# A change to a kernel

A Trainium2 kernel in raw Bass. Each change is traced through the code before it is run; then its result is given, and at the end why.

## The inputs

From the reference program:

~~~python
kernel_name = 'mk_flamingo_gated_d2_seqx_r4_8abd23'
~~~

The reference program's inputs, by name, type and shape:

~~~text
x: float32 [4, 1024, 256]
ctx_1024: float32 [4, 77, 256]
mask_BxS2_bk0: bool [4, 77]
g_xattn: float32 [2]
g_ffn: float32 [2]
L0_xattn_Wq: float32 [256, 256]
L0_xattn_bq: float32 [256]
L0_xattn_Wk: float32 [256, 256]
L0_xattn_bk: float32 [256]
L0_xattn_Wv: float32 [256, 256]
L0_xattn_bv: float32 [256]
L0_xattn_Wo: float32 [256, 256]
L0_xattn_bo: float32 [256]
L0_ffn_router_weight: float32 [8, 256]
L0_ffn_gate_up_proj: float32 [8, 256, 256]
L0_ffn_down_proj: float32 [8, 256, 128]
L0_ffn_shared_gate_w: float32 [512, 256]
L0_ffn_shared_up_w: float32 [512, 256]
L0_ffn_shared_down_w: float32 [256, 512]
L0_ffn_shared_expert_gate_w: float32 [1, 256]
L1_xattn_W_Q: float32 [256, 1024]
L1_xattn_W_K: float32 [256, 1024]
L1_xattn_W_V: float32 [256, 1024]
L1_xattn_W_O: float32 [1024, 256]
L1_ffn_gate_w: float32 [32, 256]
L1_ffn_w_gate_up: float32 [32, 256, 256]
L1_ffn_w_down: float32 [32, 128, 256]
L1_ffn_shared_w_gate_up: float32 [256, 256]
L1_ffn_shared_w_down: float32 [128, 256]
~~~

## The kernel

This version passes the check below. Parts that the changes do not touch are left out, as marked.

~~~python
from contextlib import ExitStack
import numpy as np
import concourse.bass as bass
from concourse import mybir
ALU = mybir.AluOpType
ACT = mybir.ActivationFunctionType
AX = mybir.AxisListType
F32 = mybir.dt.float32
BF16 = mybir.dt.bfloat16
I32 = mybir.dt.int32
F32R = mybir.dt.float32r
P = 128
B, L, D = 4, 1024, 256
S = 77
T = B * L
TILES = T // P
CHUNK = 512
CT = CHUNK // P
CHUNKS = T // CHUNK
KD = D // P
BS = B * S
TOPK = 13
WROW = L + S - 1
E0, UNITS = 8, 12
# ... lines 25 to 27 left out
BLOCKS = T * K0 // (2 * P) + E0 - 1
PAD0 = E0 * REGION0
R0 = E0 + 2
# ... lines 31 to 42 left out
def want(eng, sem, value):
    if isinstance(value, int) and value <= 0:
        return
    eng.wait_ge(sem, value)
# ... lines 47 to 52 left out
class Chain:
    def __init__(self, eng, sem, passed):
        self.passed = passed
        self.eng, self.sem, self.base, self.i, self.local = eng, sem, 0, None, 0
# ... lines 57 to 63 left out
    def mark(self, ins):
        ins.then_inc(self.sem, 1)
        if self.i is None:
            self.base += 1
            return self.base
        self.local += 1
        return self.per * self.i + (self.base + self.local)
# ... lines 71 to 74 left out
def build(nc, io):
    root = ExitStack()
    with root:
        def sem(name):
            return root.enter_context(nc.semaphore(name))
        def sb(name, shape, dt=F32, at=root):
            return at.enter_context(nc.sbuf_tensor(name, shape, dt))
        bank = root.enter_context(nc.psum_tensor("bank", [P, 8, 512], F32))
        x = sb("x_res", [P, TILES, D])
        ident = sb("ident", [P, P])
# ... lines 85 to 87 left out
        onerow = sb("onerow", [1, P], BF16)
        early = root.enter_context(ExitStack())
# ... lines 90 to 96 stand in the diff
        rstd = sb("rstd", [P, 2, CT], at=early)
# ... lines 98 to 105 left out
        w_d = nc.dram_tensor("w_d", (B, WROW), F32, kind="Internal").ap()
# ... lines 107 to 118 left out
        def ln_stats_job(dve, q, c, par):
            wait_apart(dve, ln_xn, 4 * (q - 1), passed)
            tile0 = c * CT
            for t in range(CT):
                dve.bn_stats(bst[:, par, t, :], x[:, bass.ds(tile0 + t, 1), :]).then_inc(ln_bst, 1)
# ... lines 124 to 131 left out
        def ln_norm_job(dve, q, c, par):
# ... lines 133 to 135 left out
            for t in range(CT):
                dve.tensor_scalar(xn[:, par, t, :], x[:, bass.ds(tile0 + t, 1), :], mv[:, par, t, 0:1],
                                  rstd[:, par, t:t + 1], ALU.subtract, ALU.mult).then_inc(ln_xn, 1)
# ... lines 139 to 145 left out
        def ln_evict_job(act, q, par):
            act.wait_ge(ln_T, q + 1)
            for k in range(KD):
                act.activation(xnT[:, par, k, :], bank[:, k, :], ACT.Copy).then_inc(ln_xT, 1)
        one = ExitStack()
        with one:
# ... lines 152 to 155 left out
            wqT0 = sb("wqT0", [P, KD, D], at=one)
            wv0 = sb("wv0", [P, KD, D], at=one)
            wo0 = sb("wo0", [P, KD, D], at=one)
            bias0 = sb("bias0", [P, 3, KD], at=one)
            kT0 = sb("kT0", [P, KD, BS], at=one)
# ... lines 161 to 166 stand in the diff
            sumU = sb("sumU", [P, 8, B], at=one)
            difV = sb("difV", [P, 8, B], at=one)
            htab = sb("htab", [P, 8, CHUNK], at=one)
            urow = sb("urow", [B, L + 1], at=one)
            even = sb("even", [B, L], at=one)
# ... lines 172 to 193 left out
            fold_out, vwo_mm, vwo_out = sem("fold_out"), sem("vwo_mm"), sem("vwo_out")
            s_mm, s_out, s_stored = sem("s_mm"), sem("s_out"), [sem("s_stored0"), sem("s_stored1")]
            skew_in, uv_mm, uv_out = [sem("skew_in0"), sem("skew_in1")], sem("uv_mm"), sem("uv_out")
            h_mm, ex_ready, nm_ready, w_ready, w_stored = (sem("h_mm"), sem("ex_ready"), sem("nm_ready"),
                                                           sem("w_ready"), sem("w_stored"))
            w1_in = [sem(f"w1_in{i}") for i in range(NH)]
            kv1_mm, k1_out, v1_out = sem("kv1_mm"), sem("k1_out"), sem("v1_out")
            f1_mm, f1_out = sem("fold1_mm"), sem("fold1_out")
# ... lines 202 to 207 stand in the diff
                def _(sp):
# ... lines 209 to 213 left out
                    for b in range(B):
                        sp.dma_start(vwo0[S:S + 1, b, :], io["bo0"].rearrange("(a n) -> a n", a=1)).then_inc(bo_in, 16)
# ... lines 216 to 222 left out
                    for c in range(CHUNKS):
                        b, half = c // 2, c % 2
                        sp.wait_ge(s_out, c + 1)
                        for copy in range(2):
                            sp.dma_start(st_d[b, :, copy * L + half * CHUNK:copy * L + (half + 1) * CHUNK],
                                         sT[:, half, :]).then_inc(s_stored[half], 16)
# ... lines 229 to 236 left out
                    sp.wait_ge(w_ready, 2)
                    sp.dma_start(w_d, wrow[:]).then_inc(w_stored, 16)
                    sp.wait_ge(w_stored, 16)
                @block.gpsimd
                def _(pool):
                    pool.memset(ident[:], 0.0).then_inc(ident_zero, 1)
# ... lines 243 to 269 left out
                def _(act):
# ... lines 271 to 319 left out
                    def keys_values(m):
# ... lines 321 to 324 left out
                        act.activation(vT1[:, m % 2, :], bank[:, 5, 0:BS], ACT.Copy).then_inc(v1_out, 1)
# ... lines 326 to 349 left out
                    for m in range(CHUNKS // 2, CHUNKS):
# ... lines 351 to 353 left out
                        if m == CHUNKS - 2:
                            act.wait_ge(nm_ready, 1)
                            act.activation(expm, mean[:], ACT.Exp, bias=negmax[:, 0:1]).then_inc(ex_ready, 1)
                    for par in range(2):
# ... lines 358 to 363 stand in the diff
                    for m in range(KD):
# ... lines 365 to 368 left out
                    for b in range(B):
                        dve.wait_ge(vwo_mm, b + 1)
                        dve.tensor_copy(vwo0[0:S, b, :], bank[0:S, 4 + b, 0:D]).then_inc(vwo_out, 1)
# ... lines 372 to 382 left out
                    dve.wait_ge(vwo_out, B)
                    dve.tensor_scalar(vwo0[:], vwo0[:], tg[0:S + 1, 0:1], None, ALU.mult).then_inc(vwo_out, 1)
# ... lines 385 to 388 left out
                    dve.wait_ge(h_mm, 1)
# ... lines 390 to 403 left out
                    dve.tensor_scalar(negmax[:], top[:, 0:1], -1.0, None, ALU.mult).then_inc(nm_ready, 1)
                    dve.wait_ge(ex_ready, 1)
                    step(dve.scalar_tensor_tensor(wsel[:], left2, NEG, expm, ALU.is_equal, ALU.mult,
                                                  accum_out=wsum[:, 0:1]))
                    step(dve.reciprocal(wsum[:, 1:2], wsum[:, 0:1]))
# ... lines 409 to 414 stand in the diff
                    for base, w in ((0, wk0), (2, wv0)):
# ... lines 416 to 480 left out
                    def correlation():
# ... lines 482 to 489 left out
                        last.then_inc(h_mm, 1)
                    ln_transpose_job(pe, 0, 0)
                    pe.wait_ge(vwo_out, B)
# ... lines 493 to 510 left out
                            correlation()
# ... lines 512 to 518 stand in the diff
            wgu_lo = sb("wgu_lo", [P, KD, UNITS * 2 * P], F32R, at=two)
            wd_hi = sb("wd_hi", [P, UNITS * D], F32R, at=two)
            wd_lo = sb("wd_lo", [P, UNITS * D], F32R, at=two)
            wr_hi = sb("wr_hi", [P, KD, R0], F32R, at=two)
            wr_lo = sb("wr_lo", [P, KD, R0], F32R, at=two)
            wgu_e = sb("expert0_gate_up", [P, 2, KD, 2 * P], at=two)
            wd_e = sb("expert0_down", [P, 2, D], at=two)
            x_hi = sb("x_hi", [P, 2, KD, CHUNK], F32R, at=two)
            x_lo = sb("x_lo", [P, 2, KD, CHUNK], F32R, at=two)
# ... lines 528 to 533 left out
            lg = sb("logits", [P, 2, CT, R0], at=two)
# ... lines 535 to 553 left out
            slotk0 = sb("slotk0", [P, CT * K0], at=two)
# ... lines 555 to 566 stand in the diff
            ownf = sb("owner_f", [1, BLOCKS], at=two)
            idle = sb("idle_block", [1, BLOCKS], at=two)
            clrf = sb("clear_f", [1, E0], at=two)
# ... lines 570 to 576 stand in the diff
                                                               sem("x_hi_ready"))
# ... lines 578 to 582 left out
            mt_ones, mt_in = sem("mt_ones"), [sem("mt_in0"), sem("mt_in1")]
            ap_mm, ap_out, lg_mm, lg_out = sem("ap_mm"), sem("ap_out"), sem("lg_mm"), sem("lg_out")
            z_ready, th_ready, cw_ready = sem("z_ready"), sem("th_ready"), sem("cw_ready")
            gate_mm, up_mm, sg_ready, prod_ready, hi_ready, lo_ready, down_mm, chunk_added = (
# ... lines 587 to 592 stand in the diff
            rank_mm, RMM = f1_mm, 8 * CHUNKS
# ... lines 594 to 596 left out
            consts0, CONST0 = kT0_ready, KD
# ... lines 598 to 636 left out
            with nc.Block() as block:
                @block.sync
                def _(sp):
                    def load_part(q):
# ... lines 641 to 644 left out
                            sp.wait_ge(part_out[q % 2], POUT + 32 * dmas(q - 2))
# ... lines 646 to 652 stand in the diff
                          .then_inc(in_e[e % 2], 16)
                        sp.dma_start(wd_e[:, e % 2, :], io["wd0"][e * P:(e + 1) * P, :]).then_inc(in_e[e % 2], 16)
                    RS, RA = SLOTS // P // CHUNKS, T // P // CHUNKS
                    slots_v = slots_d[CAP:CAP + SLOTS, :].rearrange("(p c r) w -> p c r w", p=P, c=CHUNKS)
                    acc_v = acc_d[0:T, :].rearrange("(p c r) w -> p c r w", p=P, c=CHUNKS)
                    def clear(c):
                        sp.dma_start(slots_v[:, c, :, :], bass.AP(zrow[:].tensor, 0, [[ROW, P], [0, RS], [1, ROW]]))\
                          .then_inc(cleared, 16)
                        sp.dma_start(acc_v[:, c, :, :], bass.AP(zrow[:].tensor, 0, [[ROW, P], [0, RA], [1, D]]))\
                          .then_inc(cleared, 16)
                    def clear_rows0(row):
                        sp.dma_start(slots0_d[row, :].rearrange("(p r) w -> p r w", p=P),
# ... lines 665 to 679 stand in the diff
                            sp.wait_ge(w_lo_ready, 2 + c + 1)
# ... lines 681 to 702 left out
                def _(pool):
                    pool.memset(zrow[:], 0.0).then_inc(z_zero, 1)
                    pool.memset(tri0[:], 1.0).then_inc(consts0_zero, 1)
                    pool.wait_ge(z_zero, 1)
                    pool.memset(zrow[:, D:D + 1].bitcast(I32), int(FAR)).then_inc(z_done, 1)
                    pool.wait_ge(consts0_zero, CZERO + 1)
# ... lines 709 to 715 stand in the diff
                    pool.memset(rows0[:, :, D + 2:ROW0], 0.0).then_inc(consts0, 1)
                    pool.iota(kth0[:], pattern=[[1, CT * K0], [0, E0]], base=1, channel_multiplier=0,
                              allow_small_or_imprecise_dtypes=True).then_inc(consts0, 1)
                    pool.iota(ebase0[:], pattern=[[REGION0, E0]], base=0, channel_multiplier=0,
                              allow_small_or_imprecise_dtypes=True).then_inc(consts0, 1)
                    pool.iota(outrow0[:], pattern=[[K0 * P, TILES], [1, K0]], base=0, channel_multiplier=K0).then_inc(consts0, 1)
                    pool.wait_ge(w_hi_ready, 3)
                    pool.tensor_tensor(wd_lo[:, E0 * D:], wd0[:].rearrange("p u n -> p (u n)"), wd_hi[:, E0 * D:].bitcast(F32),
                                       ALU.subtract).then_inc(wd_lo_ready, 1)
                    ln_rstd_job(pool, QB, 0)
                    pool.iota(thr[:], pattern=[[2 * P, T // (2 * P)]], base=0, channel_multiplier=0,
                              allow_small_or_imprecise_dtypes=True).then_inc(consts0, 1)
                    pool.iota(blk[:], pattern=[[1, BLOCKS]], base=0, channel_multiplier=0,
                              allow_small_or_imprecise_dtypes=True).then_inc(consts0, 1)
                    def low_part(c, u):
# ... lines 731 to 733 left out
                        pool.tensor_tensor(act_lo[:, u % 2, :], prod0[:, u % 2, :], act_hi[:, u % 2, :].bitcast(F32),
                                           ALU.subtract).then_inc(lo_ready, 1)
                    def dispatch(c, j):
                        pool.wait_ge(placed, PLACED + c + 1)
                        for i in range(2 * j, 2 * j + 2):
                            pool.indirect_dma_start(
# ... lines 740 to 746 stand in the diff
                            dispatch(c, 0)
# ... lines 748 to 767 left out
                    for i in range(NY0):
                        pool.wait_ge(moved[i], moved_to[i] + 32 * len(range(i, BLOCKS, NY0)))
                @block.scalar
                def _(act):
                    act.activation(wr_hi[:], wr0[:], ACT.Copy).then_inc(w_hi_ready, 1)
                    act.activation(wgu_hi[:, :, E0 * 2 * P:], wgu0[:], ACT.Copy).then_inc(w_hi_ready, 1)
                    act.activation(wd_hi[:, E0 * D:], wd0[:].rearrange("p u n -> p (u n)"), ACT.Copy).then_inc(w_hi_ready, 1)
                    def evict(c):
                        act.wait_ge(ln_T, c + QB + 1)
                        want(act, up_mm, SU * (c - 1))
                        for k in range(KD):
                            act.activation(x_hi[:, c % 2, k, :], bank[:, k, :], ACT.Copy).then_inc(x_hi_ready, 1)
# ... lines 780 to 783 left out
                    def unit(c, u):
# ... lines 785 to 790 left out
                        act.activation(act_hi[:, u % 2, :], prod0[:, u % 2, :], ACT.Copy).then_inc(hi_ready, 1)
                    def split(e):
                        act.wait_ge(in_e[e % 2], XIN + 32 * (e // 2 + 1))
                        act.activation(wgu_hi[:, :, unit_cols(e)], wgu_e[:, e % 2, :, :], ACT.Copy)
                        act.activation(wd_hi[:, e * D:(e + 1) * D], wd_e[:, e % 2, :], ACT.Copy).then_inc(w_hi_ready, 1)
                    def part_high(q):
                        act.wait_ge(part_in[q % 2], PIN + 16 * dmas(q))
                        act.activation(staged(q, False)[:, 0:width(q)].bitcast(F32R), staged(q, True)[:, 0:width(q)], ACT.Copy)\
                           .then_inc(part_hi_ready, 1)
                    def store_part(q):
                        act.wait_ge(part_lo_ready, PLO + q + 1)
# ... lines 802 to 809 stand in the diff
                            store_part(2 * c - 1)
                        if n < CHUNKS:
# ... lines 812 to 817 stand in the diff
                        if c >= 0:
# ... lines 819 to 839 left out
                    def block_hidden(s):
                        act.wait_ge(hT_mm, HT + s + 1)
                        act.wait_ge(down_mm, U0 + s - 1)
                        act.activation(act_hi[:, s % 2, 0:2 * P], bank[:, 6 + s % 2, 0:2 * P], ACT.Copy).then_inc(hi_ready, 1)
# ... lines 844 to 863 left out
                            store_part(q)
# ... lines 865 to 871 stand in the diff
                                          bank[:, 0:2, :].rearrange("p a (t n) -> p (a t) n", n=D), ALU.add).then_inc(ap_out, 1)
                        dve.wait_ge(ap_out, c + 1)
                        ln_stats_job(dve, c + QB, c, c % 2)
                    def normalise(c):
# ... lines 876 to 880 left out
                        for t in range(CT):
                            src = x[:, c * CT + t, :].rearrange("p (a n) -> p a n", a=1).broadcast_to([P, K0, D])
                            dve.tensor_scalar(rows[:, t, :, 0:D], src, mv[:, c % 2, t, 0:1], rstd[:, c % 2, t:t + 1],
                                              ALU.subtract, ALU.mult).then_inc(ln_xn, 1)
                    def low_rows(c):
                        dve.wait_ge(x_hi_ready, 2 * c + 2)
                        want(dve, up_mm, SU * (c - 1))
                        for k in range(KD):
                            dve.tensor_tensor(x_lo[:, c % 2, k, :], bank[:, k, :], x_hi[:, c % 2, k, :].bitcast(F32),
                                              ALU.subtract).then_inc(ln_xT, 1)
# ... lines 891 to 893 left out
                        return ap.rearrange("p t (a e) -> p t a e", a=1).broadcast_to([P, CT, K0, E0])
# ... lines 895 to 901 stand in the diff
                            last = dve.max(v8[:, par, t, :], lg[:, par, t, 0:E0])
                        step(last)
                        dve.tensor_tensor(z[:, par, 0, :], v8[:, par, :, 0], v8[:, par, :, 1], ALU.subtract)
                        dve.tensor_copy(z[:, par, 1, :], lg[:, par, :, E0]).then_inc(z_ready, 1)
                        top = step.mark(dve.tensor_tensor(pick[:, par, :, :], lg[:, par, :, 0:E0], over_t(v8[:, par, :, 0]),
# ... lines 907 to 916 left out
                        for t in range(c * CT, c * CT + CT):
                            add = dve.tensor_tensor(cum0[:, t + 1, :], cum0[:, t, :], selb[:, t, :], ALU.add)
                            if t < c * CT + CT - 1:
                                step(add)
                        add.then_inc(rank_ready, 1)
# ... lines 922 to 930 left out
                    def weigh(c):
# ... lines 932 to 951 left out
                        dve.tensor_reduce(rows[:, :, D + 1:D + 2].rearrange("p r a -> p (r a)"),
                                          both0[:].rearrange("p t k e -> p (t k) e"), AX.X, ALU.add).then_inc(placed, 1)
# ... lines 954 to 968 left out
                    def split(e):
# ... lines 970 to 972 left out
                        dve.tensor_tensor(wd_lo[:, e * D:(e + 1) * D], wd_e[:, e % 2, :],
                                          wd_hi[:, e * D:(e + 1) * D].bitcast(F32), ALU.subtract).then_inc(w_lo_ready, 1)
# ... lines 975 to 979 left out
                    def block_table():
                        dve.wait_ge(rank_mm, RMM + CHUNKS + 1)
                        grid = [1, BLOCKS, E0]
                        def per_block(ap):
                            return ap.rearrange("p (i a) -> p i a", a=1).broadcast_to(grid)
# ... lines 985 to 1003 stand in the diff
                        step(dve.tensor_scalar(rowf[:], owner[:], float(REGION0), -float(REGION0), ALU.mult, ALU.add))
                        step.need(began)
                        step(dve.tensor_tensor(begin[:], blk[:], begin[:], ALU.subtract))
                        step(dve.scalar_tensor_tensor(rowf[:], begin[:], float(2 * P), rowf[:], ALU.mult, ALU.add))
                        step(dve.tensor_scalar(idle[:], blk[:], incl[0:1, E0 - 1:E0], FAR, ALU.is_ge, ALU.mult))
# ... lines 1009 to 1014 stand in the diff
                    dve.tensor_tensor(wr_lo[:], wr0[:], wr_hi[:].bitcast(F32), ALU.subtract).then_inc(w_lo_ready, 1)
                    dve.tensor_tensor(wgu_lo[:, :, E0 * 2 * P:], wgu0[:], wgu_hi[:, :, E0 * 2 * P:].bitcast(F32), ALU.subtract)\
                       .then_inc(w_lo_ready, 1)
                    for c in range(-1, CHUNKS):
# ... lines 1019 to 1021 left out
                        if n < CHUNKS:
# ... lines 1023 to 1031 stand in the diff
                            add_shared(c)
                        if a < CHUNKS:
# ... lines 1034 to 1050 left out
                    def block_rows(s):
                        dve.wait_ge(x_hi_ready, XHI + s + 1)
                        dve.tensor_tensor(x_lo[:, s % 2, :, 0:2 * P], bank[:, s % 2, :].rearrange("p (k t) -> p k t", k=KD),
                                          x_hi[:, s % 2, :, 0:2 * P].bitcast(F32), ALU.subtract).then_inc(ln_xT, 1)
# ... lines 1055 to 1061 left out
                    def block_hidden(s):
                        dve.wait_ge(hi_ready, U0 + s + 1)
                        dve.tensor_tensor(act_lo[:, s % 2, 0:2 * P], bank[:, 6 + s % 2, 0:2 * P],
                                          act_hi[:, s % 2, 0:2 * P].bitcast(F32), ALU.subtract).then_inc(lo_ready, 1)
# ... lines 1066 to 1085 left out
                def _(pe):
                    def product3(to, a_hi, a_lo, b_hi, b_lo, start, stop):
                        pe.matmul(to, a_hi, b_hi, start=start, stop=False)
# ... lines 1089 to 1100 stand in the diff
                        pe.wait_ge(ln_xn, 4 * q + 4)
                        want(pe, ln_xT, 2 * q)
                        for t in range(CT):
                            for k in range(KD):
                                last = pe.transpose(bank[:, k, t * P:(t + 1) * P], rows_of(c)[:, K0 * t, k * P:(k + 1) * P], ident[:])
# ... lines 1106 to 1116 stand in the diff
                        tiles = slice(c * CT, (c + 1) * CT)
                        to = bank[:, 1, 0:CT * E0]
                        pe.matmul(to, tri0[:], selb[:, tiles, :].rearrange("p t e -> p (t e)"), start=True, stop=False)
                        pe.matmul(to, allone0[:], cum0[:, tiles, :].rearrange("p t e -> p (t e)"), start=False, stop=True)\
                          .then_inc(rank_mm, 1)
                        if c == CHUNKS - 1:
                            pe.matmul(bank[:, 1, CT * E0:CT * E0 + E0], allone0[:], cum0[:, TILES, :], start=True, stop=True)\
                              .then_inc(rank_mm, 1)
                    def gate_up(c, u):
                        g = SU * c + u
                        for half, free, done, to in ((0, sg_ready, gate_mm, 4), (1, prod_ready, up_mm, 6)):
                            want(pe, free, g - 1)
                            cols = slice((2 * (E0 + u) + half) * P, (2 * (E0 + u) + half + 1) * P)
                            for k in range(KD):
                                last = product3(bank[:, to + u % 2, :], wgu_hi[:, k, cols], wgu_lo[:, k, cols],
                                                x_hi[:, c % 2, k, :], x_lo[:, c % 2, k, :], k == 0, k == KD - 1)
                            last.then_inc(done, 1)
                    def down(c, u):
                        g = SU * c + u
                        pe.wait_ge(lo_ready, g + 1)
# ... lines 1137 to 1143 stand in the diff
                            last = product3(bank[:, 2 + t // 2, (t % 2) * D:(t % 2 + 1) * D], act_hi[:, u % 2, tok],
                                            act_lo[:, u % 2, tok], wd_hi[:, cols], wd_lo[:, cols], False, u == SU - 1 and t % 2 == 1)
                        last.then_inc(down_mm, 1)
                    attention(0)
                    for c in range(-1, CHUNKS):
# ... lines 1149 to 1156 left out
                            down(c, 1)
# ... lines 1158 to 1171 stand in the diff
                            gate_up(n, 0)
# ... lines 1173 to 1184 left out
                    def block_gate_up(s):
# ... lines 1186 to 1190 left out
                        for b in range(2):
                            tok = slice(b * P, (b + 1) * P)
# ... lines 1193 to 1202 left out
                    def block_down(s):
# ... lines 1204 to 1207 left out
                        for b in range(2):
                            tok = slice(b * P, (b + 1) * P)
# ... lines 1210 to 1235 left out
        with three:
# ... lines 1237 to 1310 left out
            with nc.Block() as block:
# ... lines 1312 to 1381 left out
                    def step(n, par, scores, values, routes, dispatch):
                        if n < CHUNKS - 1:
                            add_experts(*((n // 2 * 2 + 1, n % 2) if n < CHUNKS - 2 else (CHUNKS - 1, 0)))
                            if n < CHUNKS - 2:
                                add_experts(n // 2 * 2 + 2, n % 2)
                        if n == CHUNKS - 1:
                            add_experts(CHUNKS - 1, 1)
                        if scores and n + 1 < TILES:
                            rstd("a", n + 1, 1 - par)
                        if routes:
                            rstd("b", n - 2, par)
                        if dispatch:
                            pool.wait_ge(place_ready, n - 2)
                            for k in range(K1):
                                pool.indirect_dma_start(
                                    slots_d, bass.IndirectOffsetOnAxis(ap=place[:, 1 - par, k:k + 1], axis=0),
                                    rows[:, 1 - par, :], None, bounds_check=SLOTS + CAP - 1, oob_is_err=False)\
                                    .then_inc(sent[1 - par], 16)
# ... lines 1400 to 1428 left out
                    def step(n, par, scores, values, routes, dispatch):
                        if scores:
                            exps(n, par, 0)
                        if routes:
                            act.wait_ge(b_T, n - 1)
                            want(act, r_mm, n - 3)
                            act.activation(xbT[:, par, :, :].rearrange("p k t -> p (k t)"), bank[:, 6, 0:D], ACT.Copy)\
                               .then_inc(b_xT, 1)
                        if values:
                            evict_att(n - 1, 0)
                            evict_att(n - 1, 1)
                        if scores:
                            exps(n, par, 1)
                        if values:
                            evict_att(n - 1, 2)
                        if scores and n + 1 < TILES:
                            evict_a(n + 1, 1 - par)
                        if routes:
                            act.wait_ge(r_out, n - 1)
                            want(act, actS_ready, n - 3)
                            act.activation(thg[:, par, :], bank[:, 7, 0:P], ACT.Tanh, scale=0.5).then_inc(thg_ready, 1)
                            act.wait_ge(ngm_ready, n - 1)
                            act.activation(ew[:, par, :], lg1[:, par, :], ACT.Exp, bias=ngm[:, par, :]).then_inc(ew_ready, 1)
                        if scores:
                            exps(n, par, 2)
                    steps_pipelined(first, step)
                @block.vector
                def _(dve):
# ... lines 1457 to 1498 left out
                    def scale_heads(par, h0, h1):
                        heads = att[:, par, h0 * S:h1 * S].rearrange("p (h s) -> p h s", s=S)
                        over = den[:, par, 1, h0:h1].rearrange("p (h a) -> p h a", a=1).broadcast_to([P, h1 - h0, S])
# ... lines 1502 to 1520 left out
                    def step(n, par, scores, values, routes, dispatch):
# ... lines 1522 to 1584 left out
                        if routes:
# ... lines 1586 to 1591 left out
                            half = chain.mark(dve.scalar_tensor_tensor(hid[:, par, :], thg[:, par, :], 1.0, bank[:, 7, 0:P],
# ... lines 1593 to 1622 left out
                def _(pe):
                    def product3(to, a_hi, a_lo, b_hi, b_lo, start, stop):
                        pe.matmul(to, a_hi, b_hi, start=start, stop=False)
                        pe.matmul(to, a_hi, b_lo, start=False, stop=False)
                        return pe.matmul(to, a_lo, b_hi, start=False, stop=stop)
# ... lines 1628 to 1639 left out
                    def score(n, par):
                        pe.wait_ge(wqk_in, 32 * (n // 8 + 1))
                        pe.wait_ge(a_xT, n + 1)
                        for a, (h, count) in enumerate(SPLIT):
# ... lines 1644 to 1646 left out
                            for k in range(KD):
                                tok = slice(k * P, (k + 1) * P)
# ... lines 1649 to 1771 left out
                    def step(s, j, transposed, hidden, output):
                        if hidden:
                            act.wait_ge(g_mm, s)
                            want(act, g_hid, s - 2)
                            act.activation(sgE[:, (j + 1) % 2, :], bank[:, 2 + (j + 1) % 2, 0:CAP], ACT.Silu)\
                               .then_inc(g_silu, 1)
                        if transposed:
                            act.wait_ge(g_T, s + 1)
                            want(act, g_mm, s - 1)
                            act.activation(xgT[:, j % 2, :, :].rearrange("p k t -> p (k t)"), bank[:, j % 2, :],
                                           ACT.Copy).then_inc(g_xT, 1)
# ... lines 1783 to 1785 left out
                    def step(s, j, transposed, hidden, output):
                        if hidden:
                            dve.wait_ge(g_silu, s)
                            want(dve, g_down, s - 2)
                            dve.tensor_tensor(hidT[:, (j + 1) % 2, :], sgE[:, (j + 1) % 2, :],
                                              bank[:, 2 + (j + 1) % 2, CAP:2 * CAP], ALU.mult).then_inc(g_hid, 1)
                        if output:
                            m = (j - 2) % NY
                            dve.wait_ge(g_down, s - 1)
                            for b in range(BLK):
                                last = dve.tensor_scalar(y[:, m, b, :], bank[:, 4 + j % 2, b * D:(b + 1) * D],
                                                         xg[:, (j - 2) % NB, b, D + s - 1:D + s], None, ALU.mult)
                            last.then_inc(g_y, 1)
                        if transposed:
                            dve.wait_ge(in4[j], 48 * (s // NB) + (base4[j] + 48))
                            want(dve, added4[j % 2], 16 * BLK * ((s - NY) // 2 + 1))
                            dve.tensor_tensor(target[:, j % NY, :], xg[:, j, :, D:D + 1].bitcast(I32)
                                              .rearrange("p b a -> p (b a)"), spare[:], ALU.min).then_inc(targets, 1)
# ... lines 1804 to 1807 left out
                    def step(s, j, transposed, hidden, output):
                        if transposed:
                            pe.wait_ge(in4[j], 48 * (s // NB) + (base4[j] + 48))
                            want(pe, g_xT, s - 1)
                            for b in range(BLK):
                                for k in range(KD):
                                    last = pe.transpose(bank[:, j % 2, k * CAP + b * P:k * CAP + (b + 1) * P],
                                                        xg[:, j, b, k * P:(k + 1) * P], ident[:])
                            last.then_inc(g_T, 1)
                        if hidden:
                            q, m = (j + 1) % 2, (j + NB - 1) % NB
                            pe.wait_ge(g_xT, s)
                            want(pe, g_hid, s - 2)
                            for half in range(2):
                                for k in range(KD):
                                    last = pe.matmul(bank[:, 2 + q, half * CAP:(half + 1) * CAP],
                                                     wgu[:, m, k, half * P:(half + 1) * P], xgT[:, q, k, :],
                                                     start=k == 0, stop=k == KD - 1)
                            last.then_inc(g_mm, 1)
                        if output:
                            q, m = j % 2, (j - 2) % NB
                            pe.wait_ge(g_hid, s - 1)
                            want(pe, g_y, s - 3)
                            for b in range(BLK):
                                last = pe.matmul(bank[:, 4 + q, b * D:(b + 1) * D], hidT[:, q, b * P:(b + 1) * P],
                                                 wd[:, m, :], start=True, stop=True)
                            last.then_inc(g_down, 1)
# ... lines 1835 to 1879 left out
~~~

## The check

Each version is built for the chip and then run in the instruction-level simulator with its race detector on. The run must end, and the outputs must be finite and agree with the reference within bounds. A version can fail by a data race, a semaphore race, a deadlock, NaN or inf, wrong values, a read of memory that it has not written, or a refusal by the build. The simulator fills memory that was never written with NaN and refuses most reads of bytes that still belong to an earlier tile. The race detector takes semaphore waits and drains, with what follows from them, as order. Queue order serves between TensorE's matmuls and transposes, except in the row-tile case below; on another engine it does not order a compute instruction's write after an earlier compute instruction's read, whatever the distance. It also counts as data races, when nothing orders them, two engines on one PSUM bank and 32-partition quadrant, reads included; two matmuls from different row tiles of one tiling mode into one bank and quadrant; and two Pool instructions in which different Q7 cores both read or both write the same 16 partitions, the cores being counted from each operand's start partition. A wait on an engine's compute instruction covers its earlier compute instructions. Most reads of SBUF or PSUM bytes last written under another tensor's name are refused, padding included.

## Change 1, to the kernel above

~~~diff
--- before.py
+++ after.py
@@ -90,7 +90,8 @@
         wgu0 = sb("wgu0", [P, KD, SU * 2 * P], at=early)
         wd0 = sb("wd0", [P, SU, D], at=early)
         wr0 = sb("wr0", [P, KD, R0], at=early)
-        vwo0 = sb("vwo0", [S + 1, B, D], at=early)
+        vwo0_lo = sb("vwo0_lo", [S + 1, B, D], F32R, at=early)
+        vwo0_hi = sb("vwo0_hi", [S + 1, B, D], F32R, at=early)
         bst = sb("bst", [P, 2, CT, 6], at=early)
         mv = sb("mv", [P, 2, CT, 2], at=early)
         veps = sb("veps", [P, 2, CT], at=early)
@@ -161,6 +162,7 @@
             vT0 = sb("vT0", [P, KD, BS], at=one)
             wqk0 = sb("wqk0", [P, KD, BS], at=one)
             bqk = sb("bqk", [S, B], at=one)
+            vwo0 = sb("vwo0", [S + 1, B, D], at=one)
             sT = sb("sT", [S, 2, CHUNK], at=one)
             skew = sb("skew", [S, 2, 2, L], at=one)
             signs = sb("signs", [S, 4], at=one)
@@ -202,6 +204,7 @@
             qk1_stored, vo1_stored = ([sem("qk1_stored0"), sem("qk1_stored1")],
                                       [sem("vo1_stored0"), sem("vo1_stored1")])
             mask_in, mask_ready, mask_row, wq_ready = sem("mask_in"), sem("mask_ready"), sem("mask_row"), sem("wq_ready")
+            v0_split = sem("vwo0_split")
             d1 = sem("dve_steps_1")
             with nc.Block() as block:
                 @block.sync
@@ -358,6 +361,8 @@
                         act.wait_ge(qk1_stored[par], 16 * B * 4)
                         act.wait_ge(vo1_stored[par], 16 * 2 * 4)
                     act.wait_ge(ffn0_w_in, 48)
+                    act.wait_ge(vwo_out, B + 1)
+                    act.activation(vwo0_hi[:], vwo0[:], ACT.Copy).then_inc(v0_split, 1)
                 @block.vector
                 def _(dve):
                     step = Chain(dve, d1, passed)
@@ -409,6 +414,8 @@
                     dve.tensor_scalar(wrow[:, 0:S], wsel[:, S - 1::-1], wsum[:, 1:2], None, ALU.mult).then_inc(w_ready, 1)
                     dve.tensor_scalar(wrow[:, S:WROW], wsel[:, L - 1:0:-1], wsum[:, 1:2], None, ALU.mult)\
                        .then_inc(w_ready, 1)
+                    dve.wait_ge(v0_split, 1)
+                    dve.tensor_tensor(vwo0_lo[:], vwo0[:], vwo0_hi[:].bitcast(F32), ALU.subtract)
                 @block.tensor
                 def _(pe):
                     pe.wait_ge(w0_in, 96)
@@ -512,7 +519,10 @@
         two = ExitStack()
         with two:
             NX, NY0 = 6, 4
-            mt = sb("shift_mt", [S + 1, 2, CHUNK], at=two)
+            mt = sb("shift_mt", [S + 1, CHUNK], at=two)
+            mt_hi = sb("shift_hi", [S + 1, CHUNK], F32R, at=two)
+            mt_lo = sb("shift_lo", [S + 1, CHUNK], F32R, at=two)
+            lgT = sb("logitsT", [R0, CHUNK], at=two)
             sg = sb("silu_gate", [P, 2, CHUNK], at=two)
             prod0 = sb("prod0", [P, 2, CHUNK], at=two)
             wgu_hi = sb("wgu_hi", [P, KD, UNITS * 2 * P], F32R, at=two)
@@ -555,12 +565,12 @@
             thr = sb("thresholds", [1, T // (2 * P)], at=two)
             blk = sb("block_numbers", [1, BLOCKS], at=two)
             cnt = sb("counts", [1, E0], at=two)
-            over = sb("over_threshold", [1, E0, T // (2 * P)], at=two)
+            over = lgT[0:1, BLOCKS * E0:BLOCKS * E0 + E0 * T // (2 * P)].rearrange("p (e j) -> p e j", e=E0)
             nblk = sb("expert_blocks", [1, E0], at=two)
             incl = sb("blocks_to_here", [1, E0], at=two)
             frm = sb("blocks_before", [1, E0], at=two)
-            reach = sb("reached", [1, BLOCKS, E0], at=two)
-            reached = sb("reached_start", [1, BLOCKS, E0], at=two)
+            reach = lgT[0:1, 0:BLOCKS * E0].rearrange("p (i e) -> p i e", e=E0)
+            reached = reach
             owner = sb("owner", [1, BLOCKS], at=two)
             begin = sb("begin", [1, BLOCKS], at=two)
             rowf = sb("row_f", [1, BLOCKS], at=two)
@@ -570,7 +580,6 @@
             rowtab = sb("row_table", [1, BLOCKS], I32, at=two)
             owntab = sb("owner_table", [1, BLOCKS], I32, at=two)
             clrtab = sb("clear_table", [1, E0], I32, at=two)
-            zero0 = sb("zero_row", [1, CHUNK], BF16, at=two)
             zrow = sb("zrow", [P, ROW], at=two)
             part_hi = sb("part_hi", [P, 2 * CHUNK], at=two)
             w_hi_ready, w_lo_ready, wd_lo_ready, x_hi_ready = (sem("w_hi_ready"), sem("w_lo_ready"), sem("wd_lo_ready"),
@@ -587,6 +596,10 @@
                 sem("gate_mm"), sem("up_mm"), sem("sg_ready"), sem("prod_ready"), sem("hi_ready"), sem("lo_ready"),
                 sem("down_mm"), sem("chunk_added"))
             d2 = sem("dve_steps_2")
+            mt_hi_ready, MHI = ex_ready, 1
+            mt_lo_ready, MLO = nm_ready, 1
+            lgT_mm, LTM = h_mm, 1
+            lgT_out, LTO = w_ready, 2
             moved = [sem(f"rows_moved{i}") for i in range(4)]
             y0_in = [sem("experts_added0"), sem("experts_added1")]
             rank_ready, RANK = kv1_mm, 2 * CHUNKS
@@ -646,7 +659,7 @@
                         for src, dst in parts(q, wqk_d, vwo_d, staged(q, True)):
                             sp.dma_start(dst, src).then_inc(part_in[q % 2], 16)
                     def shifted(c):
-                        sp.dma_start(mt[0:S, c % 2, :], bass.AP(w_d.tensor, c // 2 * WROW + c % 2 * CHUNK,
+                        sp.dma_start(mt[0:S, :], bass.AP(w_d.tensor, c // 2 * WROW + c % 2 * CHUNK,
                                                                 [[1, S], [1, CHUNK]])).then_inc(mt_in[c % 2], 16)
                     def expert_weights(e):
                         sp.dma_start(wgu_e[:, e % 2, :, :], io["wgu0"].rearrange("(k p) n -> p k n", p=P)[:, :, unit_cols(e)])\
@@ -665,15 +678,14 @@
                                      bass.AP(zrow[:].tensor, 0, [[ROW, P], [0, 2], [1, ROW0]])).then_inc(cleared, 16)
                     sp.wait_ge(mt_ones, 1)
                     shifted(0)
-                    shifted(1)
                     expert_weights(0)
                     expert_weights(1)
                     sp.wait_ge(z_done, 1)
                     clear_rows0(slice(PAD0, PAD0 + 2 * P))
                     for c in range(CHUNKS):
-                        if c + 2 < CHUNKS:
-                            sp.wait_ge(ap_mm, c + 1)
-                            shifted(c + 2)
+                        if c + 1 < CHUNKS:
+                            sp.wait_ge(mt_lo_ready, MLO + c + 1)
+                            shifted(c + 1)
                         clear(c)
                         if c + 2 < E0:
                             sp.wait_ge(w_hi_ready, 3 + c + 1)
@@ -709,7 +721,6 @@
                     pool.affine_select(out=tri0[:], in_=tri0[:], compare_op=ALU.is_gt, fill=0.0, base=0,
                                        pattern=[[1, P]], channel_multiplier=-1).then_inc(consts0, 1)
                     pool.memset(onerow[:], 1.0).then_inc(onerow_ready, 1)
-                    pool.memset(zero0[:], 0.0).then_inc(consts0, 1)
                     pool.memset(allone0[:], 1.0).then_inc(consts0, 1)
                     pool.memset(ones0[:], 1.0).then_inc(consts0, 1)
                     pool.memset(cum0[:, 0, :], 0.0).then_inc(consts0, 1)
@@ -740,7 +751,7 @@
                                 slots0_d, bass.IndirectOffsetOnAxis(ap=place0[:, c % 3, i:i + 1], axis=0),
                                 rows_of(c)[:, i, :], None, bounds_check=PAD0 - 1, oob_is_err=False)\
                                 .then_inc(moved[c % 3], 16)
-                    pool.wait_ge(consts0, CONST0 + 11)
+                    pool.wait_ge(consts0, CONST0 + 10)
                     for c in range(-1, CHUNKS):
                         if c >= 0:
                             low_part(c, 2)
@@ -802,8 +813,17 @@
                         for low, wqk, vwo in ((False, wqk_hi_d, vwo_hi_d), (True, wqk_lo_d, vwo_lo_d)):
                             for dst, src in parts(q, wqk, vwo, staged(q, low)):
                                 act.dma_start(dst, src).then_inc(part_out[q % 2], 16)
+                    def shifted_high(c):
+                        act.wait_ge(mt_in[c % 2], 16 * (c // 2) + 16)
+                        want(act, ap_mm, c)
+                        act.activation(mt_hi[:], mt[:], ACT.Copy).then_inc(mt_hi_ready, 1)
+                    def logits_out(c):
+                        act.wait_ge(lgT_mm, LTM + c + 1)
+                        act.activation(lgT[:], bank[0:R0, 0, :], ACT.Copy).then_inc(lgT_out, 1)
+                    act.wait_ge(mt_ones, 1)
+                    shifted_high(0)
                     for c in range(-1, CHUNKS):
-                        n = c + 1
+                        n, a = c + 1, c + 2
                         if c >= 0:
                             unit(c, 2)
                         if c >= 1:
@@ -812,6 +832,10 @@
                             evict(n)
                         if c >= 0:
                             unit(c, 3)
+                        if n < CHUNKS:
+                            logits_out(n)
+                        if a < CHUNKS:
+                            shifted_high(a)
                         if n < CHUNKS:
                             tanh(n)
                             unit(n, 0)
@@ -865,7 +889,11 @@
                 @block.vector
                 def _(dve):
                     step = Chain(dve, d2, passed)
-                    dve.memset(mt[64:S + 1, :, :], 1.0).then_inc(mt_ones, 1)
+                    dve.memset(mt[64:S + 1, :], 1.0).then_inc(mt_ones, 1)
+                    def shifted_low(c):
+                        dve.wait_ge(mt_hi_ready, MHI + c + 1)
+                        dve.tensor_tensor(mt_lo[:], mt[:], mt_hi[:].bitcast(F32), ALU.subtract)\
+                           .then_inc(mt_lo_ready, 1)
                     def add_attention(c):
                         dve.wait_ge(ap_mm, c + 1)
                         dve.tensor_tensor(x[:, c * CT:(c + 1) * CT, :], x[:, c * CT:(c + 1) * CT, :],
@@ -895,7 +923,7 @@
                     def route(c):
                         par = c % 2
                         dve.wait_ge(lg_mm, c + 1)
-                        dve.tensor_copy(lg[:, par, :, :], bank[:, 0, 0:CT * R0].rearrange("p (t e) -> p t e", e=R0))\
+                        dve.tensor_copy(lg[:, par, :, :], bank[:, 1, P:P + CT * R0].rearrange("p (t e) -> p t e", e=R0))\
                            .then_inc(lg_out, 1)
                         dve.wait_ge(lg_out, c + 1)
                         for t in range(CT):
@@ -985,19 +1013,19 @@
                         def per_expert(ap):
                             return ap.rearrange("p (a e) -> p a e", a=1).broadcast_to(grid)
                         step(dve.tensor_copy(cnt[:], bank[0:1, 1, CT * E0:CT * E0 + E0]))
-                        step(dve.tensor_tensor(over[:], cnt[:].rearrange("p (e a) -> p e a", a=1)
+                        step(dve.tensor_tensor(over, cnt[:].rearrange("p (e a) -> p e a", a=1)
                                                .broadcast_to([1, E0, T // (2 * P)]),
                                                thr[:].rearrange("p (a j) -> p a j", a=1).broadcast_to([1, E0, T // (2 * P)]),
                                                ALU.is_gt))
                         step(dve.tensor_tensor(clrf[:], cnt[:], ebase0[0:1, :], ALU.add))
                         dve.tensor_copy(clrtab[:], clrf[:])
-                        step(dve.tensor_reduce(nblk[:], over[:], AX.X, ALU.add))
+                        step(dve.tensor_reduce(nblk[:], over, AX.X, ALU.add))
                         step(dve.tensor_tensor_scan(incl[:], ones0[0:1, 0:E0], nblk[:], 0.0, ALU.mult, ALU.add))
                         step(dve.tensor_tensor(frm[:], incl[:], nblk[:], ALU.subtract))
-                        step(dve.tensor_tensor(reach[:], per_block(blk[:]), per_expert(frm[:]), ALU.is_ge))
-                        owned = step.mark(dve.tensor_reduce(owner[:], reach[:], AX.X, ALU.add))
-                        step(dve.tensor_tensor(reached[:], reach[:], per_expert(frm[:]), ALU.mult))
-                        began = step.mark(dve.tensor_reduce(begin[:], reached[:], AX.X, ALU.max))
+                        step(dve.tensor_tensor(reach, per_block(blk[:]), per_expert(frm[:]), ALU.is_ge))
+                        owned = step.mark(dve.tensor_reduce(owner[:], reach, AX.X, ALU.add))
+                        step(dve.tensor_tensor(reached, reach, per_expert(frm[:]), ALU.mult))
+                        began = step.mark(dve.tensor_reduce(begin[:], reached, AX.X, ALU.max))
                         step.need(owned)
                         step(dve.tensor_scalar(ownf[:], owner[:], float(D), -float(D), ALU.mult, ALU.add))
                         dve.tensor_copy(owntab[:], ownf[:])
@@ -1009,6 +1037,7 @@
                         step(dve.tensor_tensor(rowf[:], rowf[:], idle[:], ALU.add))
                         step(dve.tensor_scalar(rowf[:], rowf[:], float(PAD0), None, ALU.min))
                         dve.tensor_copy(rowtab[:], rowf[:]).then_inc(table_ready, 1)
+                    shifted_low(0)
                     add_attention(0)
                     normalise(0)
                     dve.wait_ge(w_hi_ready, 2)
@@ -1023,9 +1052,11 @@
                             low_rows(n)
                         if c >= 0:
                             product(c, 3)
+                        if a < CHUNKS:
+                            shifted_low(a)
                         if n < CHUNKS:
                             if n == 0:
-                                dve.wait_ge(consts0, CONST0 + 11)
+                                dve.wait_ge(consts0, CONST0 + 10)
                             route(n)
                             rank(n)
                         if c >= 0:
@@ -1089,12 +1120,15 @@
                         pe.matmul(to, a_hi, b_lo, start=False, stop=False)
                         return pe.matmul(to, a_lo, b_hi, start=False, stop=stop)
                     def attention(c):
-                        pe.wait_ge(mt_in[c % 2], 16 * (c // 2) + 16)
+                        pe.wait_ge(mt_lo_ready, MLO + c + 1)
+                        want(pe, lgT_out, LTO + c if c else 0)
                         want(pe, lg_out, c)
                         want(pe, rank_read, RREAD + c if c else 0)
                         for t in range(CT):
-                            last = pe.matmul(bank[:, t // 2, (t % 2) * D:(t % 2 + 1) * D], mt[:, c % 2, t * P:(t + 1) * P],
-                                             vwo0[:, c // 2, :], start=True, stop=True)
+                            tok = slice(t * P, (t + 1) * P)
+                            last = product3(bank[:, t // 2, (t % 2) * D:(t % 2 + 1) * D], mt_hi[:, tok],
+                                            mt_lo[:, tok], vwo0_hi[:, c // 2, :],
+                                            vwo0_lo[:, c // 2, :], True, True)
                         last.then_inc(ap_mm, 1)
                     def transposes(c):
                         q = c + QB
@@ -1106,11 +1140,14 @@
                         last.then_inc(ln_T, 1)
                     def logits(c):
                         pe.wait_ge(ln_xT, 2 * (c + QB) + 2)
+                        for k in range(KD):
+                            last = product3(bank[0:R0, 0, :], wr_hi[:, k, :], wr_lo[:, k, :], x_hi[:, c % 2, k, :],
+                                            x_lo[:, c % 2, k, :], k == 0, k == KD - 1)
+                        last.then_inc(lgT_mm, 1)
+                    def logits_back(c):
+                        pe.wait_ge(lgT_out, LTO + c + 1)
                         for t in range(CT):
-                            for k in range(KD):
-                                tok = slice(t * P, (t + 1) * P)
-                                last = product3(bank[:, 0, t * R0:(t + 1) * R0], x_hi[:, c % 2, k, tok], x_lo[:, c % 2, k, tok],
-                                                wr_hi[:, k, :], wr_lo[:, k, :], k == 0, k == KD - 1)
+                            last = pe.transpose(bank[:, 1, P + t * R0:P + (t + 1) * R0], lgT[:, t * P:(t + 1) * P], ident[0:R0, 0:R0])
                         last.then_inc(lg_mm, 1)
                     def ranks(c):
                         pe.wait_ge(rank_ready, RANK + c + 1)
@@ -1137,7 +1174,7 @@
                         if u == 0:
                             want(pe, chunk_added, c)
                             for half in range(2):
-                                pe.matmul(bank[:, 2 + half, :], onerow[0:1, :], zero0[0:1, :], start=True, stop=False)
+                                pe.matmul(bank[:, 2 + half, :], onerow[0:1, :], zrow[0:1, 0:D].bitcast(BF16), start=True, stop=False)
                         cols = slice((E0 + u) * D, (E0 + u + 1) * D)
                         for t in range(CT):
                             tok = slice(t * P, (t + 1) * P)
@@ -1158,14 +1195,16 @@
                         if n < CHUNKS:
                             if n == 0:
                                 pe.wait_ge(w_lo_ready, 2)
-                                pe.wait_ge(consts0, CONST0 + 11)
+                                pe.wait_ge(consts0, CONST0 + 10)
                             logits(n)
                         if c >= 0:
                             down(c, 2)
                         if n < CHUNKS:
-                            ranks(n)
+                            logits_back(n)
                         if c >= 0:
                             down(c, 3)
+                        if n < CHUNKS:
+                            ranks(n)
                         if a < CHUNKS:
                             attention(a)
                         if n < CHUNKS:
~~~

### Trace

1. Hunks in order:
 - `vwo0` moves from `early` to `one`; new F32R `vwo0_hi`, `vwo0_lo` in `early`.
 - New semaphore `v0_split`; ACT splits `vwo0` and DVE subtracts, at the end of block one.
 - `mt` loses its second buffer; new `mt_hi`, `mt_lo`, `lgT [R0, 512]`.
 - `over`, `reach` become views of `lgT` row 0; `reached = reach`.
 - `zero0` goes, with one `consts0` increment (11 to 10).
 - `ex_ready`, `nm_ready`, `h_mm`, `w_ready` are reused with bases 1, 1, 1, 2.
 - SP issues `shifted(c + 1)` behind `mt_lo_ready`.
 - ACT gains `shifted_high`, `logits_out`; DVE gains `shifted_low`; `route` reads bank 1 from column 128.
 - PE: split attention, transposed logits, `logits_back`, `ranks` after `down(c, 3)`, `zrow` as the zero operand.

2. `vwo0` split. ACT waits `vwo_out` B + 1 = 5. The four copies give 4 and the scaling by `tg` over all 78 rows gives 5, so the read follows the last write. DVE's `vwo0_lo` waits `v0_split` 1. PE reads both in block two behind `mt_lo_ready`, a later DVE increment, and a wait on an engine's compute instruction covers its earlier compute instructions. The hi half is covered through DVE's wait. Closed.

3. Reused semaphore bases. `ex_ready` has one printed increment, `nm_ready` one, `h_mm` one in `correlation`, `w_ready` two. They equal MHI = 1, MLO = 1, LTM = 1, LTO = 2. Lines 594-596 hold other aliases that are not printed.

4. `zrow[0:1, 0:D].bitcast(BF16)` is 256 fp32, hence 512 bf16 columns, one bank width. Pool zeroes `zrow` before its `consts0` increments, and PE waits CONST0 + 10 first. The later FAR write touches column D only, outside the operand. Removing one increment and lowering the waits from 11 to 10 agree.

5. `mt`, trips 0, 1 and 7. DVE writes ones to rows 64 to 77, SP waits `mt_ones`, and the DMA fills rows 0 to 76, so row 77 stays one. `shifted_high(0)` waits `mt_in[0]` 16; `shifted_high(1)` waits `mt_in[1]` 16 and `ap_mm` 1; `shifted_high(7)` waits `mt_in[1]` 64 and `ap_mm` 7. Does the DMA for c + 1 overwrite `mt` under a reader? SP waits MLO + c + 1, the low subtraction of c, which itself waited on ACT's read. Does ACT overwrite `mt_hi` under PE? `ap_mm >= c` covers attention(c - 1), and `mt_lo` inherits that through `mt_hi_ready`. No race here.

6. SP progress. In engine iteration c, ACT's `shifted_high(c + 2)` needs SP trip c + 1, which starts after trip c's waits `w_hi_ready` 3 + c + 1 and `w_lo_ready` 2 + c + 1, that is, ACT's and DVE's `split(c)`. ACT's printed order puts every split after `shifted_high`. If the loop calls `split(n)`, the split came an iteration earlier and nothing blocks; if it calls `split(c)`, a cycle forms. The calls lie in lines left out, so this stays open and carries no finding.

7. Logits in bank 0. `logits(n)` waits `ln_xT`, by which DVE has read the transposes and ACT's `x_hi` came before. Output `bank[0:R0, 0, :]` is ten partitions by 512 fp32, one bank, with `start` only at k = 0. ACT reads after LTM + n + 1. The next writer of bank 0, attention(n + 1), waits LTO + n + 1, which is `logits_out(n)`. `lgT` is rewritten only after `lgT_mm` of n, which PE issues after `logits_back(n - 1)`. Closed.

8. Bank 1. `logits_back` writes columns 128 to 167; `ident[0:R0, 0:R0]` fits ten input partitions. DVE's `route` copy waits `lg_mm`. `ranks(n)` writes columns 0 to 31 of the same bank, in the last chunk also 32 to 39: can that meet the copy? It waits `rank_ready`, which DVE posts after the copy, so no. A `start` there clears bits and not data, as the Trainium skill's PSUM page states, so the logits survive the `start` itself. Attention then waits `lg_out` and `rank_read`.

9. The views of `lgT` in `block_table`. With the K0 slots per token equal to 2 (the `z` difference of the two top values suggests so), BLOCKS = 4096 * 2 / 256 + 7 = 39, so `reach` takes columns 0 to 311 and `over` 312 to 439, inside 512 and disjoint. DVE waits `rank_mm` RMM + CHUNKS + 1, after the last `logits_back` read of `lgT`. Entry is ordered.

10. Inside `block_table` the sequence is:
`owned = step.mark(dve.tensor_reduce(owner[:], reach, AX.X, ALU.add))`
`step(dve.tensor_tensor(reached, reach, per_expert(frm[:]), ALU.mult))`
Before the change `reached` was its own buffer, so both instructions only read `reach`. Now the second one writes the 312 floats that the first reads. Does anything wait between them? `mark` is printed: it does `ins.then_inc(self.sem, 1)` and returns a count, with no wait. The wait for that count is `step.need(owned)`, two instructions later, after `began` is issued.

11. Could `step(...)` wait before its instruction? Its argument, the `dve.tensor_tensor` call, is evaluated first, so the instruction is already on the queue when `step` runs. Any wait it adds falls after the write. The preceding `step` of the `ALU.is_ge` covers only the write of `reach`, not the reduce.

12. Does VectorE's queue order the pair? The check states that on an engine other than TensorE queue order does not order a write after an earlier read, whatever the distance. The Trainium skill's VectorE page likewise warns that the DRAIN is a start-to-start gap and not a visibility fence. So the reduce's read of `lgT[0:1, 0:312]` and the multiply's write to it are unordered. The multiply reading and writing in place is one instruction and is not the issue.

13. Ranking. The read-then-write on `reach` is on printed lines and occurs on every schedule. The possible cycle of step 6 depends on unseen calls and would come earlier if real. The values would likely be right on a queue in order, but the detector should report the pair. The forecast is a data race in `block_table`.

Verdict before the run: it fails with a data race (chance of passing: 6 in 100).

### Result

The version failed with a data race.

~~~text
RaceCondition: Single-core race (core 0)
WRITE(logitsT) without proper synchronization with prior op READ(logitsT) which is DVE instruction #625, but this WRITE is only synchronized with DVE instructions through #624.
Prior Instruction I-4609 : DVE TensorReduce wait:S[dve_steps_2]>=151 out=[dt.float32@owner_set:[[39, 1], [1, 39]]] in=[dt.float32@logitsT_set:[[512, 1], [8, 39], [1, 8]]] op=AluOpType.add axis=AxisListType.X  update:S[dve_steps_2]++1
Current Instruction I-4610 : DVE TensorTensor out=[dt.float32@logitsT_set:[[512, 1], [1, 312]]] in=[dt.float32@logitsT_set:[[512, 1], [1, 312]], dt.float32@blocks_before_set:[[8, 1], [0, 39], [1, 8]]] op=AluOpType.mult  update:S[dve_steps_2]++1
~~~

## Trying a fix

Steps 10 to 12 found this. DVE #625, the `owner` reduce, reads `lgT`; I-4610 writes the same 312 floats, with waits only through #624. The wait for `owned` belongs before the multiply, which keeps `reached = reach`.

~~~diff
--- before.py
+++ after.py
@@ -1025,7 +1025,7 @@
                         step(dve.tensor_tensor(reach, per_block(blk[:]), per_expert(frm[:]), ALU.is_ge))
                         owned = step.mark(dve.tensor_reduce(owner[:], reach, AX.X, ALU.add))
+                        step.need(owned)
                         step(dve.tensor_tensor(reached, reach, per_expert(frm[:]), ALU.mult))
                         began = step.mark(dve.tensor_reduce(begin[:], reached, AX.X, ALU.max))
-                        step.need(owned)
                         step(dve.tensor_scalar(ownf[:], owner[:], float(D), -float(D), ALU.mult, ALU.add))
                         dve.tensor_copy(owntab[:], ownf[:])
~~~

The multiply is now issued behind the completion of the `owner` reduce, so its write follows that read. `ownf` still comes after the same wait, and `began` keeps its own. No increment is added or removed, so no count moves and no space is taken. The remaining risk is a second fault that this race hid, in the block loop or the third part, where reused semaphores rest on lines left out. That risk looks small. Chance of passing: 88 in 100.

The patched version passed the check.

The run confirms that the race on `lgT` is gone and that no second fault shows in the block loop or the third part; the patched version was not run on a chip. The body of `need` is in lines left out; that it waits for the `owner` reduce before the multiply is inferred from its use and from the pass. The patch moves that wait and adds none, keeps `reached = reach`, and gives up only the issue of the multiply ahead of the `owner` reduce's completion.

## Why change 1 failed

The check's own rule decides the case: on an engine other than TensorE, queue order does not order a write after an earlier read, whatever the distance. Before the change `reached` was its own tensor, so the multiply wrote bytes that the `owner` reduce did not read, and that separate buffer was the protection.

Harm on a chip is not run and not settled. The Trainium skill's VectorE page measures stale reads after an unsynchronized write on this engine, which is the opposite order.

The trace in hindsight. Steps 10 to 12 decided it and hold. Step 9 guessed K0 = 2, and its 39 blocks agree with the message. Step 11 needed no more than the order in which Python evaluates arguments, and the message shows no wait on the multiply. Step 12 also leans on the VectorE page, whose measurement concerns reads after writes, so the check's rule alone carries the finding.

The open doubts were step 3's unseen aliases and step 6's possible cycle over the split calls. The patched version keeps that code and passes, so neither is a fault in the simulator. Step 13's remark that the values would likely be right was not tested.

To carry over. When a change makes two tensors share bytes, look for every earlier instruction that reads those bytes, on the same engine too unless it is TensorE, and check that a wait or drain that covers that read stands before the instruction that now overwrites them, not merely before the use of the read's result. A wait on a later compute instruction of the reading engine covers the read as well, where the read is a compute instruction's and not a DMA's.
